# A change to a kernel

A Trainium2 kernel in raw Bass. Each change is traced through the code before it is run; then its result is given, and at the end why.

## The inputs

From the reference program:

~~~python
kernel_name = 'mk_recurrent_d1_jaxref_r8_8d5eb6'
~~~

The reference program's inputs, by name, type and shape:

~~~text
L0_attn_hidden_states: float32 [2, 1024, 512]
L0_attn_W_in: float32 [2048, 512]
L0_attn_conv_w: float32 [1024, 4]
L0_attn_conv_b: float32 [1024]
L0_attn_W_x: float32 [64, 1024]
L0_attn_W_dt: float32 [1024, 32]
L0_attn_b_dt: float32 [1024]
L0_attn_A_log: float32 [1024, 16]
L0_attn_D: float32 [1024]
L0_attn_W_out: float32 [512, 1024]
L0_ffn_gate_w: float32 [512, 8]
L0_ffn_expert_w: float32 [8, 512, 512]
~~~

## The kernel

This version passes the check below. Parts that the changes do not touch are left out, as marked.

~~~python
from contextlib import ExitStack
import concourse.bass as bass
from concourse import mybir
F32 = mybir.dt.float32
I32 = mybir.dt.int32
ALU = mybir.AluOpType
ACT = mybir.ActivationFunctionType
AX_X = mybir.AxisListType.X
P = 128
BATCH, SEQ, H = 2, 1024, 512
D_IN, N, K, R, E = 1024, 16, 4, 32, 8
TOK = BATCH * SEQ
TC = 512
NCH = TOK // TC
PER_ROW = SEQ // TC
NT = D_IN // P
HK = H // P
TT = TC // P
NG = 4
NQ = N // NG
CH = P // NG
NR = P // CH
UNITS = NR * NQ
SSM = R + 2 * N
# ... lines 25 to 27 left out
TILES = NCH * NT
# ... lines 29 to 34 left out
RT = SEQ // P
SLOTS = 2 * RT + E - 1
ROWS = SLOTS * P
CONSTS = 2 * P + SLOTS + RT + P + BATCH * (E + 1)
FOUR_QUADS = (4, 6, 20, 22)
POOL_QUADS = {n: (0, 1, 2, 3) if n in FOUR_QUADS else (0, 1, 2) for n in range(TILES) if 2 <= n % (PER_ROW * NT) < 14}
# ... lines 41 to 47 stand in the diff
def act_turns(k):
    return sum(j not in VECTOR_TURNS for j in range(k))
# ... lines 50 to 55 left out
def slots_at(c, t):
    return SLOT_STEPS[c // PER_ROW].get(NT * (c % PER_ROW) + t, (None, None))
# ... lines 58 to 63 left out
def on_pool(m):
    return m % NQ in POOL_QUADS.get(m // NQ, ())
def dve_pairs(m):
    return m - pool_pairs(m)
def kept_states(m):
    c, rest = divmod(m, NQ * NT)
# ... lines 70 to 76 stand in the diff
        def ps(name, *shape):
            return ctx.enter_context(nc.psum_tensor(name, [P, *shape], F32))
        def sem(name):
            return ctx.enter_context(nc.semaphore(name))
        xnT = sb("xnT", 2, HK, TC)
        w_out = sb("w_out", NT, H)
        drive = sb("drive", RING, NR, TC)
        rep = sb("rep", 2, NR, 2, TC)
        w_ring = sb("w_ring", 2, HK, H)
# ... lines 86 to 89 left out
        mean_w = sb("mean_w", SSM)
        eps = sb("eps", 1)
        xy = sb("xy", 2, NT, TC)
        gate = sb("gate", TC)
        moe = sb("moe", TT, H)
# ... lines 95 to 97 left out
        no_halo = sb("no_halo", K - 1)
        t_e, t_w, t_l = sb("t_e", TC), sb("t_w", TC), sb("t_l", TC)
        dtu = sb("dtu", 2, TC)
        dt, u = dtu[:, 0, :], dtu[:, 1, :]
        dt_in = sb("dt_in", TC)
# ... lines 103 to 121 stand in the diff
        stats, mv = stats.rearrange("p (k f) -> p k f", f=6), mv.rearrange("p (k f) -> p k f", f=2)
        nv, nl, nr, nt_ = (spare[1][:, 128 + 16 * k:144 + 16 * k] for k in range(4))
        logit = spare[2][:, 0:128].rearrange("p (t e) -> p t e", e=E)
# ... lines 125 to 131 left out
        before, ones, slot_no = consts[:, 0:P], consts[:, P:2 * P], consts[:, 2 * P:2 * P + SLOTS]
        steps = consts[:, 2 * P + SLOTS:2 * P + SLOTS + RT]
        goes_on = consts[:, 2 * P + SLOTS + RT:2 * P + SLOTS + RT + P]
        row_on = consts[:, 2 * P + SLOTS + RT + P:]
# ... lines 136 to 146 stand in the diff
        tiles, tile1 = (f_ps[:, lo:lo + BATCH * (E + 1)].rearrange("p (b e) -> p b e", e=E + 1) for lo in (160, 192))
        row_ps, e_no = f_ps[:, 224:256], f_ps[:, 256:256 + BATCH * SLOTS]
        rank = x_ps[:, 0:P].rearrange("p (t e) -> p t e", e=E)
        first, second = x_ps[:, P:2 * P], x_ps[:, 2 * P:3 * P]
        picks = x_ps[:, P:3 * P].rearrange("p (k s) -> p k s", k=2)
        m1, r1 = x_ps[:, 3 * P:3 * P + 16], x_ps[:, 3 * P + 16:3 * P + 32]
        def x_bank(j):
            return (x_ps[:, :], sc[:, 2, :], sc[:, 3, :])[j % 3] if j < NT else x_ps[:, :]
        def padded(j):
            if j >= NT or j % 3 == 0:
                return x_pad[:, :]
# ... lines 158 to 165 stand in the diff
            return (x_ps[:, :], dt_ps[:, :], f_ps[:, :], sc[:, 0, :])[i]
        def gate_bank(c, t):
            return x_ps if t == NT - 1 and c < NCH - 1 else dt_ps
# ... lines 169 to 180 left out
        def turns_done(eng, count):
            eng.wait_ge(tr_ev, act_turns(count))
            if vector_turns(count):
                eng.wait_ge(tr_dv, vector_turns(count))
        def xn_part(c, h):
            return xnT[:, c, h, :] if c < 2 else later_xnT[:, c - 2, h, :]
        s_const = sem("s_const")
# ... lines 188 to 197 left out
        s_rep = [[sem(f"s_rep{a}_{h}") for h in range(2)] for a in range(2)]
        s_wo = sem("s_wo")
        s_stage, s_xnT = sem("s_stage"), sem("s_xnT")
        s_ev, s_keep, s_s = sem("s_ev"), sem("s_keep"), sem("s_s")
        s_res = [sem(f"s_res{c}") for c in range(NCH)]
        s_out = [sem(f"s_out{i}") for i in range(TT)]
# ... lines 204 to 211 left out
        lgT_mm, lgT_ok, lg_mm = sem("lgT_mm"), sem("lgT_ok"), sem("lg_mm")
# ... lines 213 to 226 stand in the diff
        conv_ok, x_ok = sem("conv_ok"), sem("x_ok")
# ... lines 228 to 250 left out
        def low_done(eng, m):
            if on_pool(m):
                eng.wait_ge(pool_ok, pool_pairs(m + 1))
            else:
                eng.wait_ge(low_ok, dve_pairs(m + 1))
        def drives_done(eng, count):
            eng.wait_ge(drive_ok, count)
        def rep_landed(eng, k):
            for h in range(2):
                eng.wait_ge(s_rep[k % 2][h], REP // 2 * (k // 2 + 1))
        @block.sync
        def _(sp):
            for i in range(TT // 2):
                sp.dma_start(x_in[:, i, :], x_t[i]).then_inc(s_x0[i], 16)
            sp.dma_start(x_w[:, :, :].rearrange("p t (k m) -> p t k m", k=HK),
# ... lines 266 to 272 stand in the diff
                for i in range(TT):
# ... lines 274 to 281 left out
                sp.dma_start(w_x[:, :, :], wx_in[j % NT]).then_inc(s_wx, 16)
# ... lines 283 to 292 stand in the diff
            def stage_xnT():
# ... lines 294 to 304 stand in the diff
                if j >= 2:
                    sp.wait_ge(f_mm, SLOTS * b + j - 1)
                row = sp.value_load(e_row[0:1, SLOTS * b + j:SLOTS * b + j + 1], min_val=0, max_val=P * (E - 1))
                sp.dma_start(w_ring[:, j % 2, :, :], w_rows[bass.ds(row, P), :, :]).then_inc(s_wr[j % 2], 16)
            def load_xnT(c):
                sp.wait_ge(g_mm, NT * (c - 1))
                sp.wait_ge(s_stage, 16 * (NCH - 2))
                sp.dma_start(xnT[:, c % 2, :, :], xnT_rows[c - 2]).then_inc(s_xnT, 16)
            def spread(k):
# ... lines 314 to 317 left out
                for r in range(NR):
                    rows = rep_rows[k % 2, CH * r:CH * (r + 1), :].rearrange("c (o f) -> c o f", o=1)
                    sp.dma_start(rep[:, k % 2, r, :, :].rearrange("p k t -> p (k t)"),
                                 rows.broadcast_to([CH, NG, 2 * TC])).then_inc(s_rep[k % 2][r // 2], 16)
            def store_rows(c):
                sp.wait_ge(dtin_ok, c + 1)
                sp.dma_start(bc_dram[c], dt_in[R:R + 2 * N, :]).then_inc(s_bc0, 16)
            def spread_rows(c, q, k, dst, done):
                rows = bc_dram[c, k:k + N, :].rearrange("(o g q) t -> q o g t", o=1, q=NQ)[q]
                sp.dma_start(dst[:, q, :], rows.broadcast_to([CH, NG, TC])).then_inc(done[q], 16)
# ... lines 328 to 339 left out
            def store(c, i):
# ... lines 341 to 345 left out
                sp.dma_start(out_t[k], first_rows(c, i)).then_inc(s_out[i], 16)
            def load_kept(c):
                b = c // PER_ROW
                sp.wait_ge(f_mm, SLOTS * (b + 1))
                sp.wait_ge(s_keep, 16 * TT * (b + 1))
                sp.dma_start(w_ring[:, 0, :, :], s_rows[b].rearrange("(i p) h -> p i h", p=P)).then_inc(s_s, 16)
            def load_residual(c):
                rows = x[TC * c:TC * (c + 1), :].rearrange("(i p) h -> p i h", p=P)
                if c == NCH - 1:
                    sp.wait_ge(g_mm, NT * c)
                    sp.dma_start(xnT[:, 0, :, :], rows).then_inc(s_res[c], 16)
# ... lines 357 to 359 left out
                sp.dma_start(w_ring[:, 1, :, :], rows).then_inc(s_res[c], 16)
            store_rows(0)
            spread_b(0, 0)
            sp.wait_ge(s_xn, 16 * 16)
            sp.wait_ge(tr_mm, 16)
            spread(0)
            spread_c(0, 0)
# ... lines 367 to 378 stand in the diff
                if not even and t == NT - 2:
# ... lines 380 to 393 left out
                if n + 1 < TILES:
                    spread(n + 1)
                    load_w_g(n + 1)
                if even and t == 1:
# ... lines 398 to 412 stand in the diff
                    spread_c(c + 1, 1)
                if late_x(c, t) is not None:
                    load_w_x(NT * (c + 1) + late_x(c, t) + 1)
# ... lines 416 to 421 stand in the diff
                        store(c - 1, i)
                if c and even and t == 2:
# ... lines 424 to 427 left out
            for i in range(TT):
                sp.wait_ge(s_out[i], 16 * NCH)
        @block.gpsimd
        def _(pool):
            pool.memset(ident_i[:, :], 0.0).then_inc(id_zero, 1)
# ... lines 433 to 485 stand in the diff
                    return
# ... lines 487 to 493 left out
                pool.tensor_tensor(drive[:, m % RING, :, :], rep[:, n % 2, :, 1, :],
                                   b_all[:, q:q + 1, :].broadcast_to([P, NR, TC]), ALU.mult).then_inc(drive_ok, 1)
            def low_products(m):
# ... lines 497 to 501 left out
                if c % PER_ROW < PER_ROW - 1:
                    pool.wait_ge(state_ok, kept_states(m) + 1)
                if t == 0:
# ... lines 505 to 515 stand in the diff
                for i in range(lo, hi):
                    pool.wait_ge(moe_ok, TT * c + i + 1)
                    pool.tensor_tensor(moe[:, i, :], w_ring[:, 0, i, :], moe[:, i, :], ALU.mult).then_inc(kept_mul, 1)
            def add_residual(c, i):
# ... lines 520 to 525 left out
                pool.tensor_tensor(moe[:, i, :], moe[:, i, :], residual(c, i), ALU.add).then_inc(o_add, 1)
# ... lines 527 to 534 left out
            for h in range(2):
                pool.wait_ge(s_rep[0][h], REP // 2)
                pool.tensor_tensor(drive[:, 0, 2 * h:2 * h + 2, :], rep[:, 0, 2 * h:2 * h + 2, 1, :],
                                   b_all[:, 0:1, :].broadcast_to([P, 2, TC]), ALU.mult).then_inc(drive_ok if h else first_half, 1)
            drives(1)
# ... lines 540 to 572 stand in the diff
                if chunk_end:
# ... lines 574 to 584 stand in the diff
                    add_residual(c - 1, 3)
# ... lines 586 to 592 stand in the diff
                    add_residual(c - 1, 1)
# ... lines 594 to 600 stand in the diff
            for i in range(TT // 2, TT):
# ... lines 602 to 607 left out
            def copy_transposed(tiles):
                for k in tiles:
                    act.wait_ge(tr_mm, k + 1)
                    act.copy(*turned(k)).then_inc(tr_ev, 1)
            def copy_x(j):
# ... lines 613 to 618 left out
                act.activation(padded(j)[:, 0:K - 1], pad, ACT.Copy).then_inc(pad_ok, 1)
                act.wait_ge(x_mm, j + 1)
                act.copy(padded(j)[:, K - 1:], x_bank(j)).then_inc(x_ev, 1)
# ... lines 622 to 625 left out
                act.activation(halo[:, t, :], padded(j)[:, TC:TC + K - 1], ACT.Copy).then_inc(halo_ok, 1)
            def silu_x(j):
                c, t = divmod(j, NT)
                act.wait_ge(conv_ok, j + 1)
                act.activation(xy[:, c % 2, t, :], xy[:, c % 2, t, :], ACT.Silu).then_inc(x_ok, 1)
            act.wait_ge(ln_v, 1)
# ... lines 632 to 638 stand in the diff
            act.wait_ge(ln_v, 2)
            link(act.activation(nl[:, TT:], nv[:, TT:], ACT.Ln))
            act.activation(nr[:, TT:], nl[:, TT:], ACT.Exp, scale=-0.5).then_inc(ln_r, 1)
# ... lines 642 to 651 left out
            def exponent(k):
# ... lines 653 to 657 left out
                act.activation(t_e[:, :], t_e[:, :], ACT.Exp, scale=-1.0).then_inc(exp_ok, 1)
                if pe_log(k):
                    act.activation(dt_ps[:, :], dt_ps[:, :], ACT.Relu).then_inc(relu_ok, 1)
            def logarithm(k):
# ... lines 662 to 664 left out
                if pe_log(k):
                    act.wait_ge(w_ok, k + 1 + pe_logs(k))
                    act.activation(t_w[:, :], t_w[:, :], ACT.Identity, scale=-1.0, bias=1.0).then_inc(w_ok, 1)
# ... lines 668 to 670 left out
            def keep_dt(k):
# ... lines 672 to 674 left out
                act.copy(dt, dt_ps[:, :]).then_inc(dt_cp, 1)
            def keep_states(m, h):
# ... lines 677 to 680 left out
                lo = column(t, q, 2 * h)
# ... lines 682 to 685 left out
                act.activation(state[:, lo:lo + 2], last, ACT.Copy).then_inc(state_ok, 1)
            def decays(m, h):
# ... lines 688 to 703 left out
                for r in (2 * h, 2 * h + 1):
                    lo = column(t, q, r)
                    act.activation(sc[:, r, :], rep[:, n % 2, r, 0, :], ACT.Exp,
                                   scale=a_neg[:, lo:lo + 1]).then_inc(decay_ok, 1)
            def copy_slot_T(b, j):
                if j is None:
                    return
                m = SLOTS * b + j
# ... lines 712 to 719 stand in the diff
                    return
                m = SLOTS * b + j
# ... lines 722 to 729 stand in the diff
                    return
                m = SLOTS * b + j
                act.wait_ge(f_ev, m + 1)
                act.dma_start(slot_rows[b][P * j:P * (j + 1), :], y_slot[:, :]).then_inc(s_ys, 16)
            def copy_out(c, i):
                act.wait_ge(o_mm, TT * c + i + 1)
                if c:
                    act.wait_ge(s_out[i], 16 * c)
                act.copy(moe[:, i, :], x_ps[:, :]).then_inc(s_ev, 1)
            def store_out(c, i):
                b = c // PER_ROW
                act.wait_ge(s_ev, TT * b + i + 1)
                act.dma_start(s_rows[b][P * i:P * (i + 1), :], moe[:, i, :]).then_inc(s_keep, 16)
            def keep_rows(k):
                act.wait_ge(dt_cp, k + 1)
                act.wait_ge(dt_ok, k + 1)
                if k >= 2:
                    rep_landed(act, k - 2)
                act.dma_start(rep_rows[k % 2], dtu[:, :, :].rearrange("p k t -> p (k t)")).then_inc(s_dtu, 16)
            def diagonal(n):
                if n:
                    act.wait_ge(skip_mm, n)
                act.activation(diag[:, :], ident[:, :], ACT.Copy, scale=dsk[:, n % NT:n % NT + 1]).then_inc(diag_ok, 1)
            def silu_gate(n):
                c, t = divmod(n, NT)
                act.wait_ge(g_mm, n + 1)
# ... lines 756 to 776 stand in the diff
                if c:
                    act.wait_ge(dt_ok, NT * c)
                act.activation(t_e[0:SSM, :], ssm_bank(c)[0:SSM, :], ACT.Square).then_inc(sq_ok, 1)
            def rms_root(c):
                act.wait_ge(mean_mm, c + 1)
                link(act.activation(t_w[0:SSM, :], mean_bank(c)[0:SSM, :], ACT.Ln, bias=eps[0:SSM, 0:1]))
                act.activation(t_w[0:SSM, :], t_w[0:SSM, :], ACT.Exp, scale=-0.5).then_inc(ssm_r, 1)
# ... lines 784 to 789 left out
            act.copy(logit_T[:, :], f_ps[:, :]).then_inc(lgT_ok, 1)
# ... lines 791 to 798 left out
            for n in range(TILES):
                c, t = divmod(n, NT)
                m = NQ * n
                b, even = c // PER_ROW, c % PER_ROW == 0
                first_slot, second_slot = slots_at(c, t)
# ... lines 804 to 809 left out
                if chunk_end:
# ... lines 811 to 818 stand in the diff
                diagonal(n)
# ... lines 820 to 843 left out
                if not even and t == NT - 1:
                    act.preload_act_table_set(SILU)
                    silu_moe(c - 1, 0, TT)
                    act.preload_act_table_set(LNEXP)
                copy_slot_y(b, first_slot)
# ... lines 849 to 855 stand in the diff
                decays(m + 3, 1)
                if not even and t in (0, 1):
                    copy_out(c - 1, 2 * t)
                if not even and t in (0, 1):
                    store_out(c - 1, 2 * t)
                if rms_tile:
# ... lines 862 to 871 stand in the diff
        @block.vector
        def _(dve):
# ... lines 874 to 895 left out
            def variances(lo, hi):
# ... lines 897 to 901 left out
                dve.tensor_scalar(nv[:, lo:hi], mv[:, lo:hi, 1], LN_EPS, None, ALU.add).then_inc(ln_v, 1)
# ... lines 903 to 917 left out
            def route_ranks():
# ... lines 919 to 927 left out
                for f in range(E - 1):
                    dve.tensor_tensor(beats[:, :, f, f + 1:], logit[:, :, f + 1:],
                                      logit[:, :, f:f + 1].broadcast_to([P, 16, E - 1 - f]), ALU.is_gt).then_inc(dve_link, 1)
# ... lines 931 to 943 left out
            def route_rows():
# ... lines 945 to 949 left out
                for to in (tile0, tile1):
                    dve.tensor_tensor_scan(to.rearrange("p b e -> p (b e)"), row_on, tiles.rearrange("p b e -> p (b e)"), 0.0,
                                           ALU.mult, ALU.add).then_inc(dve_link, 1)
# ... lines 953 to 1016 left out
            def times_x(k):
# ... lines 1018 to 1025 left out
                dve.tensor_tensor(u, dt_ps[:, :], xy[:, c % 2, t, :], ALU.mult).then_inc(dt_ok, 1)
# ... lines 1027 to 1034 left out
            def scans(m, h):
# ... lines 1036 to 1044 left out
                for r in (2 * h, 2 * h + 1):
                    lo = column(t, q, r)
                    to = drive[:, m % RING, r, :] if h == 0 and on_pool(m) else sc[:, r, :]
                    dve.wait_ge(decay_ok, NR * m + r + 1)
                    dve.tensor_tensor_scan(to, sc[:, r, :], drive[:, m % RING, r, :],
                                           state[:, lo:lo + 1] if follows else 0.0,
                                           ALU.mult, ALU.add).then_inc(scan_ok, 1)
# ... lines 1052 to 1067 left out
            def gate_tile(n):
                c, t = divmod(n, NT)
# ... lines 1070 to 1081 stand in the diff
                dve.wait_ge(moe_ok, k + 1)
                dve.tensor_tensor(first_rows(c, i), out_bank(c, i), first_rows(c, i), ALU.mult).then_inc(o_mul, 1)
            def add_residual_last(i):
                c = NCH - 1
                dve.wait_ge(o_mul, TT * (c // PER_ROW) + i + 1)
                dve.wait_ge(s_res[c], 16)
                dve.tensor_tensor(first_rows(c, i), first_rows(c, i), residual(c, i), ALU.add).then_inc(last_add, 1)
# ... lines 1089 to 1108 left out
            for n in range(TILES):
# ... lines 1110 to 1114 left out
                even = c % PER_ROW == 0
# ... lines 1116 to 1145 left out
                elif n + 2 < TILES and not pe_log(n + 2):
                    step_sizes(n + 2)
# ... lines 1148 to 1154 stand in the diff
                add_residual_last(i - 1)
            add_residual_last(TT - 1)
        @block.tensor
        def _(pe):
# ... lines 1159 to 1191 left out
            def next_x(j):
# ... lines 1193 to 1195 left out
                if j == NT:
                    pe.wait_ge(prob_ok, 1)
                if t == 0:
# ... lines 1199 to 1201 left out
                    if c >= 2 and c % PER_ROW == 0:
                        pe.wait_ge(s_ev, TT * (c // PER_ROW))
                    elif c >= 2:
                        pe.wait_ge(o_mul, TT * (c // PER_ROW))
# ... lines 1206 to 1211 left out
            def means_of(c):
                pe.wait_ge(sq_ok, c + 1)
                pe.wait_ge(x_ok, NT * (c + 1))
                pe.matmul(mean_bank(c)[0:SSM, :], mean_w[0:SSM, :], t_e[0:SSM, :], start=True, stop=True).then_inc(mean_mm, 1)
# ... lines 1216 to 1235 left out
            def gate_in(n):
# ... lines 1237 to 1242 left out
                else:
                    pe.wait_ge(dt_ok, min(n + 2, TILES))
                    pe.wait_ge(dt_cp, min(n + 2, TILES))
# ... lines 1246 to 1249 left out
            def turn_slot(b, j):
# ... lines 1251 to 1253 left out
                pe.wait_ge(s_gx[m % 2], 16 * (m // 2 + 1))
# ... lines 1255 to 1260 left out
                last.then_inc(xt_mm, 1)
# ... lines 1262 to 1272 left out
            def skip(n):
# ... lines 1274 to 1277 left out
                pe.matmul(y_ps[:, :], diag[:, :], xy[:, c % 2, t, :], start=True, stop=False).then_inc(skip_mm, 1)
# ... lines 1279 to 1285 left out
            def out_tile(c, i, lo=0, hi=NT):
# ... lines 1287 to 1289 left out
                pe.wait_ge(gated, NT * c + hi)
                if c % PER_ROW == 0 and lo == 0:
                    if i == 0:
                        pe.wait_ge(g_ok, NT * (c + 1))
                    else:
                        pe.wait_ge(s_ev, TT * b + i)
                elif c % PER_ROW and c < NCH - 1:
                    if i == 0:
                        pe.wait_ge(g_ok, NT * (c + 1))
                    elif i == 1:
                        pe.wait_ge(f_ev, SLOTS * (b + 1))
                    else:
                        pe.wait_ge(o_mul, TT * b + i - 1)
                elif c == NCH - 1 and lo == 0:
                    if i == 0:
                        pe.wait_ge(s_ev, TT * (b + 1))
                    elif i == 1:
                        pe.wait_ge(g_ok, TILES)
                    elif i == 2:
                        pe.wait_ge(f_ev, SLOTS * (b + 1))
# ... lines 1310 to 1322 left out
            for t in range(NT):
                if t >= 3:
# ... lines 1325 to 1331 stand in the diff
                add_ssm(0, t)
# ... lines 1333 to 1346 left out
            for n in range(TILES):
                c, t = divmod(n, NT)
                m = NQ * n
                b, even = c // PER_ROW, c % PER_ROW == 0
                first_slot, second_slot = slots_at(c, t)
# ... lines 1352 to 1415 left out
def kernel(**inputs):
# ... lines 1417 to 1427 left out
    mean_w = np.zeros((SSM, SSM), f)
    for lo, count in ((0, R), (R, N), (R + N, N)):
# ... lines 1430 to 1439 left out
    w_out = v["W_out"].T.reshape(2, HK, P, H).transpose(0, 2, 1, 3)
    arrays = {
# ... lines 1442 to 1446 left out
        "wring": np.concatenate([experts, w_out]),
        "gate_w": gate_w.reshape(HK, P, CH).transpose(1, 0, 2),
        "means": mean_w,
        "a_log": v["A_log"].reshape(NT, NR, CH, NG, NQ).transpose(2, 3, 0, 4, 1).reshape(P, NT * UNITS),
# ... lines 1451 to 1457 stand in the diff
    nc = bacc.Bacc("TRN2", target_bir_lowering=False, num_devices=1)
    aps = [nc.dram_tensor(k, a.shape, I32 if a.dtype == np.int32 else F32, kind="ExternalInput").ap()
           for k, a in arrays.items()]
    bc = nc.dram_tensor("bc_rows", (NCH, 2 * N, TC), F32, kind="Internal").ap()
# ... lines 1462 to 1471 stand in the diff
~~~

## The check

Each version is built for the chip and then run in the instruction-level simulator with its race detector on. The run must end, and the outputs must be finite and agree with the reference within bounds. A version can fail by a data race, a semaphore race, a deadlock, NaN or inf, wrong values, a read of memory that it has not written, or a refusal by the build. The simulator fills memory that was never written with NaN and refuses most reads of bytes that still belong to an earlier tile.

## Change 1, to the kernel above

~~~diff
--- before.py
+++ after.py
@@ -41,7 +41,10 @@
 POOL_QUADS[15], POOL_QUADS[30] = (0, 1), (0,)
 SLOT_STEPS = ({2: (0, 1), 3: (2, 3), 4: (4, 5), 5: (6, 7), 6: (8, 9), 7: (10, 11), 8: (12, None), 9: (13, 14), 10: (15, 16), 11: (17, 18), 12: (19, 20), 13: (21, 22)},
               {2: (None, 0), 3: (1, 2), 4: (3, 4), 5: (5, 6), 6: (7, 8), 7: (9, 10), 8: (11, 12), 9: (13, 14), 10: (15, 16), 11: (17, 18), 12: (19, 20), 13: (21, 22)})
-LATE_PUTS = [(2, 0), (2, 2), (11, 2), (12, 0), (12, 2), (13, 0), (13, 2), (13, 3)]
+CLEARS = {n: (4 * (n - 1), min(4 * n, SLOTS)) for n in range(1, 7)}
+TAKES = [6, 7, 8, 9, 10, 11, 12, 13]
+PUTS = {(0, 3): (0, 3), (1, 0): (3, 6), (1, 1): (6, 8)}
+PUTS.update({(n + (n < 13), 0 if n < 13 else 3): (RT + i, RT + i + 1) for i, n in enumerate(TAKES)})
 VECTOR_LOG = (0, 1, 2, 3, 4, 5, 7, 8, 10, 11, 12, 16, 17, 18, 19, 21, 23, 24, 26, 27, 28, 29, 31)
 EARLY_X = {3: 1, 4: 3, 5: 5, 6: 7}
 LATE_X = {2: 0, 3: 2, 4: 4, 5: 6}
@@ -70,7 +73,7 @@
     kept = 2 * NQ * NT * ((c + 1) // 2)
     return kept + (2 * rest if c % PER_ROW < PER_ROW - 1 else 0)
 def scan_moe(nc, x, wx_in, wg_in, wdt_in, wxp, wring, gate_w, means, a_log, conv_w, conv_b, d_skip,
-             token_ids, route_consts, bc_dram, rep_rows, xn_rows, xnT_rows, order, slot_rows, s_rows, out):
+             route_consts, bc_dram, rep_rows, xn_rows, xnT_rows, slot_x, slot_rows, s_rows, out):
     with ExitStack() as ctx:
         def sb(name, *shape, dtype=F32):
             return ctx.enter_context(nc.sbuf_tensor(name, [P, *shape], dtype))
@@ -103,19 +106,17 @@
         x_slot = sb("x_slot", 2, H)
         xT_slot = sb("xT_slot", HK, P)
         y_slot = sb("y_slot", H)
-        res = sb("res", H)
+        zeros = sb("zeros", H)
         state = sb("state", NT * UNITS)
         a_neg = sb("a_neg", NT * UNITS)
         cw, cb, dsk = sb("cw", NT * K), sb("cb", NT), sb("dsk", NT)
         ident = sb("ident", P)
         stack = sb("stack", CH)
         diag = sb("diag", P)
-        tok_ids = sb("tok_ids", 16, dtype=I32)
         rows = sb("rows", 2 * 16, dtype=I32)
         row1, row2 = rows[:, 0:16], rows[:, 16:32]
         p1, p2 = sb("p1", 16), sb("p2", 16)
         e_row = sb("e_row", BATCH * SLOTS, dtype=I32)
-        slot_tok = sb("slot_tok", BATCH * SLOTS, dtype=I32)
         w_gate = x_slot[:, 1, 0:HK * CH].rearrange("p (k e) -> p k e", k=HK)
         spare = [moe[:, i, :] for i in range(TT)]
         ident_i, stats, mv = spare[0][:, 0:P], spare[1][:, 0:96], spare[1][:, 96:128]
@@ -136,11 +137,10 @@
         e_both = spare[1][:, 416:448].rearrange("p (k t) -> p k t", k=2)
         e1, e2 = e_both[:, 0, :], e_both[:, 1, :]
         over = spare[2][:, 256:384].rearrange("p (g j) -> p g j", j=RT)
-        logit_T, past = res, res[:, 0:BATCH * SLOTS * (E - 1)].rearrange("p (b j e) -> p b j e", j=SLOTS, e=E - 1)
+        logit_T, past = x_slot[:, 0, :], x_slot[:, 0, 0:BATCH * SLOTS * (E - 1)].rearrange("p (b j e) -> p b j e", j=SLOTS, e=E - 1)
         x_in = rep[:, :, :, :, :].rearrange("p a r k t -> p (a r k) t")
         x_w = drive[:, 0:2, :, :].rearrange("p s r t -> p (s r) t")
         later_xnT = xy[:, 1, :, :].rearrange("p (c k) t -> p c k t", k=HK)
-        pair_buf = [x_slot[:, 0, :], xT_slot[:, :, :].rearrange("p k m -> p (k m)"), y_slot[:, :], res[:, :]]
         sc = ps("sc_ps", NR, TC)
         y_ps, x_ps, dt_ps, f_ps = ps("y_ps", TC), ps("x_ps", TC), ps("dt_ps", TC), ps("f_ps", TC)
         pos, count = f_ps[:, 0:P], f_ps[:, P:P + BATCH * E]
@@ -158,8 +158,10 @@
             return drive[:, 1 + j % 3, 0:2, :].rearrange("p r t -> p (r t)")[:, 0:TC + K - 1]
         def first_rows(c, i):
             return moe[:, i, :] if c < NCH - 1 else xy[:, 0, i, :]
-        def second_rows(c, i):
-            return pair_buf[i] if c < NCH - 1 else xy[:, 0, TT + i, :]
+        def staged(k, s):
+            if k < RT:
+                return w_ring[:, k // HK, k % HK, :] if s else w_out[:, k, :]
+            return moe[:, 2 * (k % 2) + s, :]
         def out_bank(c, i):
             if c < NCH - 1:
                 return x_ps[:, :] if i % 2 == 0 else f_ps[:, :]
@@ -213,14 +215,14 @@
         lg_d, lg_e = sem("lg_d"), sem("lg_e")
         pick_ok, pos_mm = sem("pick_ok"), sem("pos_mm")
         slot_ok, prob_ok = sem("slot_ok"), sem("prob_ok")
-        tok_zero = sem("tok_zero")
-        s_zero, s_xn = sem("s_zero"), sem("s_xn")
-        s_scat, s_list = [sem(f"s_scat{b}") for b in range(BATCH)], sem("s_list")
+        zero_ok = sem("zero_ok")
+        s_zero, s_xn = [sem(f"s_zero{b}") for b in range(BATCH)], sem("s_xn")
+        s_take, s_scat = [sem(f"s_take{s}") for s in range(3)], [sem(f"s_scat{b}") for b in range(BATCH)]
         s_gx = [sem(f"s_gx{s}") for s in range(2)]
         xt_mm, xt_ev = sem("xt_mm"), sem("xt_ev")
         s_ys = sem("s_ys")
         s_pair = [sem(f"s_pair{i}") for i in range(TT)]
-        scaled, comb_ok, comb_last = sem("scaled"), sem("comb_ok"), sem("comb_last")
+        scaled = sem("scaled")
         diag_ok, skip_mm = sem("diag_ok"), sem("skip_mm")
         x_mm, x_ev = sem("x_mm"), sem("x_ev")
         pad_ok, tap_ok, halo_ok = sem("pad_ok"), sem("tap_ok"), sem("halo_ok")
@@ -266,7 +268,7 @@
                          wx_in.rearrange("t p k m -> p t k m")).then_inc(s_xw, 16)
             for dst, src in ((a_neg[:, :], a_log), (w_ssm[:, :, :], wxp), (w_gate, gate_w),
                              (cw[:, :], conv_w), (cb[:, :], conv_b), (dsk[:, :], d_skip),
-                             (mean_w[0:SSM, :], means), (tok_ids[:, :], token_ids),
+                             (mean_w[0:SSM, :], means),
                              (consts[:, :], route_consts)):
                 sp.dma_start(dst, src).then_inc(s_const, 16)
             for g in range(1, NCH):
@@ -283,10 +285,11 @@
             load_w_g(0)
             sp.dma_start(w_dt[:, :, :], wdt_in.rearrange("t p m -> p t m")).then_inc(s_wdt, 16)
             load_w_x(NT)
-            sp.wait_ge(tok_zero, 1)
-            for b in range(BATCH):
-                sp.dma_start(order[b].rearrange("(p j) o -> p (j o)", p=P),
-                             slot_tok[:, SLOTS * b:SLOTS * (b + 1)]).then_inc(s_zero, 16)
+            def clear_slots(b, lo, hi):
+                sp.dma_start(slot_x[b].rearrange("(p j) h -> p j h", p=P)[:, lo:hi, :],
+                             zeros[:, :].rearrange("p (o h) -> p o h", o=1).broadcast_to([P, hi - lo, H])).then_inc(s_zero[b], 16)
+            sp.wait_ge(zero_ok, 1)
+            clear_slots(0, 0, SLOTS)
             for k in range(16):
                 sp.wait_ge(xn_ok, k + 1)
                 sp.dma_start(xn_rows[P * k:P * (k + 1), :], x_in[:, k, :]).then_inc(s_xn, 16)
@@ -294,11 +297,24 @@
                 for c in range(2, NCH):
                     turns_done(sp, TT * (c + 1))
                     sp.dma_start(xnT_rows[c - 2], later_xnT[:, c - 2, :, :]).then_inc(s_stage, 16)
-            def load_order(b):
-                sp.wait_ge(s_scat[b], 16 * 2 * RT)
-                sp.dma_start(slot_tok[:, SLOTS * b:SLOTS * (b + 1)],
-                             order[b].rearrange("(j p) o -> p (j o)", p=P),
-                             allow_slow_non_contiguous=True).then_inc(s_list, 16)
+            def take_first():
+                sp.dma_start(w_out[:, :, :], xn_rows[0:P * RT, :].rearrange("(k p) h -> p k h", p=P)).then_inc(s_take[2], 16)
+            def take_rows(k):
+                if k == RT:
+                    sp.wait_ge(prob_ok, 1)
+                elif k >= RT + 2:
+                    sp.wait_ge(s_scat[1], 16 * 2 * (k - RT - 1))
+                for s in range(2):
+                    sp.dma_start(staged(k, s), xn_rows[P * k:P * (k + 1), :]).then_inc(s_take[k % 2], 16)
+            def load_slot(b, j):
+                if j >= SLOTS:
+                    return
+                m = SLOTS * b + j
+                if j == 0:
+                    sp.wait_ge(s_scat[b], 16 * 2 * RT)
+                if m >= 2:
+                    sp.wait_ge(xt_mm, m - 1)
+                sp.dma_start(x_slot[:, m % 2, :], slot_x[b][P * j:P * (j + 1), :]).then_inc(s_gx[m % 2], 16)
             def load_expert(b, j):
                 if j >= SLOTS:
                     return
@@ -367,12 +383,14 @@
             for q in range(1, NQ):
                 spread_b(0, q)
                 spread_c(0, q)
+            take_first()
             stage_xnT()
             for n in range(TILES):
                 c, t = divmod(n, NT)
                 b, even = c // PER_ROW, c % PER_ROW == 0
                 first_slot, second_slot = slots_at(c, t)
                 if n == 2:
+                    sp.wait_ge(s_scat[0], 16 * 2 * RT)
                     for half in range(2):
                         sp.dma_start(w_out[:, HK * half:HK * (half + 1), :], wring[E + half]).then_inc(s_wo, 16)
                 chunk_end = t == NT - 1 and c < NCH - 1
@@ -398,15 +416,21 @@
                     if c:
                         sp.wait_ge(kept_mul, TT * b)
                         load_residual(c - 1)
-                    load_order(b)
+                    load_slot(b, 0)
                     load_expert(b, 0)
                 if even and t == 2:
                     if c:
                         sp.wait_ge(o_add, TT * c)
+                    load_slot(b, 1)
                     load_expert(b, 1)
                 if c and t == 1 and c + 1 < NCH:
                     load_xnT(c + 1)
+                if n in CLEARS:
+                    clear_slots(1, *CLEARS[n])
+                if n in TAKES:
+                    take_rows(RT + TAKES.index(n))
                 if first_slot is not None:
+                    load_slot(b, first_slot + 2)
                     load_expert(b, first_slot + 2)
                 if chunk_end:
                     spread_b(c + 1, NQ - 1)
@@ -416,6 +440,7 @@
                 if early_x(c, t) == NT - 1 and c + 2 < NCH:
                     load_w_x(NT * (c + 2))
                 if second_slot is not None:
+                    load_slot(b, second_slot + 2)
                     load_expert(b, second_slot + 2)
                 if not even and t == NT - 1:
                     for i in range(TT):
@@ -433,53 +458,38 @@
             pool.wait_ge(id_zero, 1)
             pool.affine_select(out=ident[:, :], in_=ident_i[:, :], compare_op=ALU.not_equal, fill=1.0, base=0,
                                pattern=[[-1, P]], channel_multiplier=1).then_inc(id_ok, 1)
-            pool.memset(slot_tok[:, :], 0).then_inc(tok_zero, 1)
-            def put_in_order(b, lo, hi):
-                for k in range(RT * b + lo, RT * b + hi):
-                    for row in (row1, row2):
-                        pool.indirect_dma_start(order[b][:, :], bass.IndirectOffsetOnAxis(ap=row[:, k:k + 1], axis=0),
-                                                tok_ids[:, k:k + 1], None).then_inc(s_scat[b], 16)
-            def puts_at(n, q):
-                if n == 0:
-                    return 0, (0, 0, 3, 5)[q], (0, 3, 5, 7)[q]
-                if n == 1 and q == 0:
-                    return 0, RT - 1, RT
-                if (n, q) in LATE_PUTS:
-                    k = LATE_PUTS.index((n, q))
-                    return 1, k, k + 1
-                return 0, 0, 0
-            def gather_slot(b, j):
-                m = SLOTS * b + j
-                if m >= 2:
-                    pool.wait_ge(xt_mm, m - 1)
-                pool.indirect_dma_start(x_slot[:, m % 2, :], None, xn_rows[:, :],
-                                        bass.IndirectOffsetOnAxis(ap=slot_tok[:, m:m + 1], axis=0)).then_inc(s_gx[m % 2], 16)
-            def gather_after(b, j):
-                if j is None:
-                    return
-                if j == 0:
-                    if b:
-                        pool.wait_ge(comb_ok, TT * (PER_ROW * b - 1) + 1)
-                    pool.wait_ge(s_list, 16 * (b + 1))
-                    gather_slot(b, 0)
-                if j + 1 < SLOTS:
-                    gather_slot(b, j + 1)
-            def gather_pairs(c, lo, hi):
+            pool.memset(zeros[:, :], 0.0).then_inc(zero_ok, 1)
+            def put_rows(lo, hi):
+                for k in range(lo, hi):
+                    b = k // RT
+                    if k == 0:
+                        pool.wait_ge(slot_ok, 1)
+                    if k % RT == 0:
+                        pool.wait_ge(s_zero[b], 16 * len(CLEARS) if b else 16)
+                    pool.wait_ge(scaled, 2 * (k + 1))
+                    for s, row in enumerate((row1, row2)):
+                        pool.indirect_dma_start(slot_x[b][:, :], bass.IndirectOffsetOnAxis(ap=row[:, k:k + 1], axis=0),
+                                                staged(k, s), None).then_inc(s_scat[b], 16)
+            def gather_first(c):
                 b = c // PER_ROW
-                if lo == 0:
-                    pool.wait_ge(s_ys, 16 * SLOTS * (b + 1))
-                if lo == 0 and c < NCH - 1:
+                pool.wait_ge(s_ys, 16 * SLOTS * (b + 1))
+                if c < NCH - 1:
                     pool.wait_ge(s_keep, 16 * TT * (b + 1))
-                    pool.wait_ge(comb_ok, TT * c)
-                elif lo == 0:
+                    pool.wait_ge(s_scat[1], 16 * 2 * RT)
+                else:
                     pool.wait_ge(o_mm, TT * c)
-                for i in range(lo, hi):
-                    k = TT * c + i
+                for i in range(TT):
                     if 0 < c < NCH - 1:
                         pool.wait_ge(s_out[i], 16 * c)
-                    for dst, row in ((first_rows(c, i), row1), (second_rows(c, i), row2)):
-                        pool.indirect_dma_start(dst, None, slot_rows[b][:, :],
-                                                bass.IndirectOffsetOnAxis(ap=row[:, k:k + 1], axis=0)).then_inc(s_pair[i], 16)
+                    pool.indirect_dma_start(first_rows(c, i), None, slot_rows[b][:, :],
+                                            bass.IndirectOffsetOnAxis(ap=row1[:, TT * c + i:TT * c + i + 1], axis=0)).then_inc(s_pair[i], 16)
+            def add_second(c):
+                b = c // PER_ROW
+                for i in range(TT):
+                    pool.wait_ge(s_pair[i], 16 * (2 * c + 1))
+                    pool.indirect_dma_start(first_rows(c, i), None, slot_rows[b][:, :],
+                                            bass.IndirectOffsetOnAxis(ap=row2[:, TT * c + i:TT * c + i + 1], axis=0),
+                                            compute_op=ALU.add).then_inc(s_pair[i], 16)
             def drives(m):
                 n, q = divmod(m, NQ)
                 if n >= TILES:
@@ -505,11 +515,6 @@
                     pool.wait_ge(s_c[q], 16 * (c + 1))
                 pool.tensor_tensor(drive[:, m % RING, 0:2, :], drive[:, m % RING, 0:2, :],
                                    c_all[:, q:q + 1, :].broadcast_to([P, 2, TC]), ALU.mult).then_inc(pool_ok, 1)
-            def combine(c, lo, hi):
-                for k in range(TT * c + lo, TT * c + hi):
-                    i = k - TT * c
-                    pool.wait_ge(scaled, 2 * (k + 1))
-                    pool.tensor_tensor(moe[:, i, :], moe[:, i, :], pair_buf[i], ALU.add).then_inc(comb_ok, 1)
             def multiply_kept(c, lo, hi):
                 b = c // PER_ROW
                 pool.wait_ge(s_s, 16 * (b + 1))
@@ -540,33 +545,21 @@
             for n in range(TILES):
                 c, t = divmod(n, NT)
                 b, even = c // PER_ROW, c % PER_ROW == 0
-                first_slot, second_slot = slots_at(c, t)
                 gathers = (c and even and t == 0) or (not even and t == NT - 2)
                 out_next = (c and even and t == 1) or (not even and t == NT - 1)
                 chunk_end = t == NT - 1 and c < NCH - 1
                 drives(NQ * n + 2)
                 low_products(NQ * n)
                 if gathers:
-                    gather_pairs(c - 1, 0, 2)
-                if out_next:
-                    combine(c - 1, 0, 2)
-                if out_next and even:
-                    combine(c - 1, 2, TT)
-                put_in_order(*puts_at(n, 0))
-                gather_after(b, second_slot)
+                    gather_first(c - 1)
+                put_rows(*PUTS.get((n, 0), (0, 0)))
                 drives(NQ * n + 3)
                 low_products(NQ * n + 1)
                 if gathers:
-                    gather_pairs(c - 1, 2, TT)
-                if out_next and not even:
-                    combine(c - 1, 2, TT)
+                    add_second(c - 1)
                 if n == TILES - 1:
-                    gather_pairs(NCH - 1, 0, 2)
-                if n == 0:
-                    pool.wait_ge(slot_ok, 1)
-                    pool.wait_ge(s_const, 16 * 9)
-                    pool.wait_ge(s_zero, 16 * BATCH)
-                put_in_order(*puts_at(n, 1))
+                    gather_first(NCH - 1)
+                put_rows(*PUTS.get((n, 1), (0, 0)))
                 if chunk_end:
                     low_products(NQ * n + 2)
                 drives(NQ * n + 4)
@@ -574,11 +567,11 @@
                     low_products(NQ * n + 3)
                 else:
                     low_products(NQ * n + 2)
-                put_in_order(*puts_at(n, 2))
+                put_rows(*PUTS.get((n, 2), (0, 0)))
                 if out_next and not even:
                     multiply_kept(c - 1, 0, 2)
                 if n == TILES - 1:
-                    gather_pairs(NCH - 1, 2, TT)
+                    add_second(NCH - 1)
                 if out_next:
                     add_residual(c - 1, 0)
                 if c and even and t == 2:
@@ -586,7 +579,7 @@
                 drives(NQ * n + 5)
                 if not chunk_end:
                     low_products(NQ * n + 3)
-                put_in_order(*puts_at(n, 3))
+                put_rows(*PUTS.get((n, 3), (0, 0)))
                 if out_next and not even:
                     multiply_kept(c - 1, 2, TT)
                 if out_next:
@@ -594,7 +587,6 @@
                     add_residual(c - 1, 2)
                     if not even:
                         add_residual(c - 1, 3)
-                gather_after(b, slots_at(c, t + 1)[0] if n + 1 < TILES else None)
         @block.scalar
         def _(act):
             links = [0]
@@ -632,7 +624,7 @@
             link(act.activation(nl[:, 0:TT], nv[:, 0:TT], ACT.Ln))
             act.activation(nr[:, 0:TT], nl[:, 0:TT], ACT.Exp, scale=-0.5).then_inc(ln_r, 1)
             copy_transposed(range(TT))
-            act.wait_ge(s_const, 16 * 9)
+            act.wait_ge(s_const, 16 * 8)
             act.activation(a_neg[:, :], a_neg[:, :], ACT.Exp).then_inc(a_exp, 1)
             for t in range(4):
                 copy_x(t)
@@ -712,8 +704,6 @@
                 act.wait_ge(xt_mm, m + 1)
                 if m:
                     act.wait_ge(f_mm, m)
-                if b and j == 0:
-                    act.wait_ge(comb_ok, TT * (PER_ROW * b - 1) + 2)
                 act.copy(xT_slot[:, :, :], f_ps[:, :].rearrange("p (k t) -> p k t", k=HK)).then_inc(xt_ev, 1)
             def copy_slot_y(b, j):
                 if j is None:
@@ -722,8 +712,6 @@
                 act.wait_ge(f_mm, m + 1)
                 if m:
                     act.wait_ge(s_ys, 16 * m)
-                if b and j == 0:
-                    act.wait_ge(comb_ok, TT * (PER_ROW * b - 1) + 3)
                 act.copy(y_slot[:, :], f_ps[:, :]).then_inc(f_ev, 1)
             def store_slot(b, j):
                 if j is None:
@@ -756,21 +744,21 @@
                 if n:
                     act.wait_ge(gated, n)
                 act.activation(gate[:, :], gate_bank(c, t)[:, :], ACT.Silu).then_inc(g_ok, 1)
-            def scale_pairs(c, lo, hi):
-                if c == 0 and lo == 0:
-                    act.wait_ge(prob_ok, 1)
+            def scale_rows(lo, hi):
+                for k in range(lo, hi):
+                    if k == 0:
+                        act.wait_ge(prob_ok, 1)
+                    if k < RT:
+                        act.wait_ge(s_take[2], 16)
+                    else:
+                        act.wait_ge(s_take[k % 2], 32 * ((k - RT) // 2 + 1))
+                    for s, prob in ((1, p2), (0, p1)):
+                        act.activation(staged(k, s), staged(k, 0 if k < RT else s), ACT.Copy,
+                                       scale=prob[:, k:k + 1]).then_inc(scaled, 1)
+            def silu_moe(c, lo, hi):
                 for i in range(lo, hi):
-                    k = TT * c + i
                     act.wait_ge(s_pair[i], 16 * 2 * (c + 1))
-                    for rows, prob in ((first_rows(c, i), p1), (second_rows(c, i), p2)):
-                        act.activation(rows, rows, ACT.Copy, scale=prob[:, k:k + 1]).then_inc(scaled, 1)
-            def silu_moe(c, lo, hi):
-                if c < NCH - 1:
-                    act.wait_ge(comb_ok, TT * c + hi)
-                    rows = moe[:, lo:hi, :]
-                else:
-                    act.wait_ge(comb_last, hi)
-                    rows = xy[:, 0, lo:hi, :]
+                rows = moe[:, lo:hi, :] if c < NCH - 1 else xy[:, 0, lo:hi, :]
                 act.activation(rows, rows, ACT.Silu).then_inc(moe_ok, hi - lo)
             def rms(c):
                 act.wait_ge(ssm_mm, c + 1)
@@ -811,8 +799,6 @@
                     softplus(n + 1)
                 elif t < NT - 1:
                     keep_dt(n + 1)
-                if (c and even and t == 1) or (not even and t == NT - 1):
-                    scale_pairs(c - 1, 2, TT)
                 copy_slot_y(b, left_slot)
                 if not even and t in (1, 2):
                     copy_out(c - 1, 2 * t - 1)
@@ -849,7 +835,11 @@
                 if late is not None:
                     copy_x(NT * (c + 1) + late)
                 store_slot(b, first_slot)
+                if n == 0:
+                    scale_rows(0, 2)
                 decays(m + 3, 0)
+                if n == 0:
+                    scale_rows(2, 5)
                 copy_slot_T(b, second_slot)
                 if rms_tile:
                     rms(c + 1)
@@ -862,10 +852,11 @@
                     rms_root(c + 1)
                 elif n + 2 < TILES:
                     softplus(n + 2)
-                if (c and even and t == 0) or (not even and t == NT - 2):
-                    scale_pairs(c - 1, 0, 2)
+                if n == 0:
+                    scale_rows(5, RT)
+                if n in TAKES:
+                    scale_rows(RT + TAKES.index(n), RT + TAKES.index(n) + 1)
                 decays(m + 4, 0)
-            scale_pairs(NCH - 1, 0, TT)
             act.preload_act_table_set(SILU)
             for i in range(TT):
                 silu_moe(NCH - 1, i, i + 1)
@@ -1070,12 +1061,6 @@
                 dve.wait_ge(sum_ok, NQ * (n + 1))
                 dve.wait_ge(g_ok, n + 1)
                 dve.tensor_tensor(xy[:, c % 2, t, :], y_ps[:, :], gate[:, :], ALU.mult).then_inc(gated, 1)
-            def combine_last(lo, hi):
-                c = NCH - 1
-                for i in range(lo, hi):
-                    k = TT * c + i
-                    dve.wait_ge(scaled, 2 * (k + 1))
-                    dve.tensor_tensor(first_rows(c, i), first_rows(c, i), second_rows(c, i), ALU.add).then_inc(comb_last, 1)
             def out_tile(c, i):
                 k = TT * c + i
                 dve.wait_ge(o_mm, k + 1)
@@ -1148,7 +1133,6 @@
                 if after_odd and t == 1:
                     out_tile(c - 1, 2)
             gate_tile(TILES - 1)
-            combine_last(0, TT)
             out_tile(NCH - 1, 0)
             for i in range(1, TT):
                 out_tile(NCH - 1, i)
@@ -1325,7 +1309,7 @@
                     pe.wait_ge(conv_ok, t - 2)
                 project_x(t, lambda h: x_w[:, t, P * h:P * (h + 1)])
                 if t == 6:
-                    pe.wait_ge(s_const, 16 * 9)
+                    pe.wait_ge(s_const, 16 * 8)
                     add_ssm(0, 0)
                     add_ssm(0, 1)
             for t in range(2, 6):
@@ -1451,7 +1435,6 @@
         "conv_w": v["conv_w"].reshape(NT, P, K).transpose(1, 0, 2).reshape(P, NT * K),
         "conv_b": v["conv_b"].reshape(NT, P).T,
         "d_skip": v["D"].reshape(NT, P).T,
-        "token_ids": np.arange(TOK, dtype=np.int32).reshape(TOK // P, P).T,
         "route_consts": consts,
     }
     arrays = {k: np.ascontiguousarray(a) for k, a in arrays.items()}
@@ -1462,10 +1445,10 @@
     rep_rows = nc.dram_tensor("rep_rows", (2, P, 2 * TC), F32, kind="Internal").ap()
     xn_rows = nc.dram_tensor("xn_rows", (TOK, H), F32, kind="Internal").ap()
     xnT_rows = nc.dram_tensor("xnT_rows", (NCH - 2, P, HK, TC), F32, kind="Internal").ap()
-    order = [nc.dram_tensor(f"order{b}", (ROWS, 1), I32, kind="Internal").ap() for b in range(BATCH)]
+    slot_x = [nc.dram_tensor(f"slot_x{b}", (ROWS, H), F32, kind="Internal").ap() for b in range(BATCH)]
     slot_rows = [nc.dram_tensor(f"slot_rows{b}", (ROWS, H), F32, kind="Internal").ap() for b in range(BATCH)]
     s_rows = [nc.dram_tensor(f"s_rows{b}", (TC, H), F32, kind="Internal").ap() for b in range(BATCH)]
     out = nc.dram_tensor("out", (TOK, H), F32, kind="ExternalOutput").ap()
-    scan_moe(nc, *aps, bc, rep_rows, xn_rows, xnT_rows, order, slot_rows, s_rows, out)
+    scan_moe(nc, *aps, bc, rep_rows, xn_rows, xnT_rows, slot_x, slot_rows, s_rows, out)
     r = run_bass_kernel_spmd(nc, [arrays], core_ids=[0])
     return r.results[0]["out"].reshape(BATCH, SEQ, H)
~~~

### Trace

1. Hunks in order.
 - Constants: `LATE_PUTS` goes; `CLEARS` (n=1..6), `TAKES` (6..13) and `PUTS` arrive.
 - Buffers: `res`, `tok_ids`, `slot_tok`, `pair_buf` go; `zeros` arrives; `logit_T`/`past` move into `x_slot[:, 0, :]`.
 - `staged(k, s)`: `w_out`/`w_ring` for k<8, `moe[:, 2*(k%2)+s]` for k>=8.
 - Semaphores: `zero_ok`, `s_zero[b]`, `s_take[3]` arrive; `tok_zero`, `s_list`, `comb_ok`, `comb_last` go.
 - SP: `clear_slots`, `take_first`, `take_rows`, `load_slot`; the `w_out` reload at n==2 gains a wait.
 - Pool: `put_rows`, `gather_first`, `add_second`; `combine` and the gathers go.
 - ACT: `scale_rows` replaces `scale_pairs`; `silu_moe` waits on `s_pair`; two `comb_ok` waits go.
 - DVE: `combine_last` goes. PE: `s_const` count 8. DRAM: `slot_x` replaces `order`.

2. Does the `s_const` count fit? The tuple now holds a_neg, w_ssm, w_gate, cw, cb, dsk, mean_w, consts: 8 loads, 128. The printed waits say `16 * 8`. Other waits on it, if any, are in left-out lines.

3. Are the clears complete? SLOTS = 2*8+8-1 = 23. Batch 0 clears 0..23 in one DMA (16). Batch 1: (0,4), (4,8), (8,12), (12,16), (16,20), (20,23), six DMAs, 96. `put_rows` at k=0 waits 16 and at k=8 waits `16 * len(CLEARS)` = 96. Every row is zeroed before a scatter, and the last clear (n=6) precedes the first batch-1 put at (7, 0). The `(p j)` split against later reads by `P * j` does not matter, since the union is all 2944 rows.

4. Is scaling before the expert legitimate? `e_row` picks one H×H matrix and `copy_slot_y` copies its product unchanged, so the path is linear in the row. p*(xW) equals (p*x)W up to rounding. Unused slots hold zeros.

5. Batch 0 staging. `take_first` loads `w_out`; ACT writes `w_ring[:, k//4, k%4]` with p2, then scales `w_out[k]` in place with p1. Puts: (0,3) k=0..2, (1,0) k=3..5, (1,1) k=6,7, total 16 scatters = 256. `load_slot(b, 0)` on SP at n=1 waits `s_scat[0]` at 256 ahead of `load_expert(0, 0)`, so `w_ring` is not overwritten early. The `w_out` reload waits the same count.

6. Can that SP wait at n=1 hang? Pool reaches (1,1) after drives(6) and drives(7), which need rep of tile 1 at most, up to `drives(NQ*n+3)`, m=7, n=1. SP issued `spread(2)` before the wait. ACT scales all eight during n=0. No cycle appears in printed lines; where DVE raises `prob_ok` is left out.

7. Does moving `logit_T` to `x_slot[:, 0]` clash? `w_gate` is in `x_slot[:, 1]`, the other half. The first `load_slot(0, 0)` follows all scatters, which follow `slot_ok` and `prob_ok`. The exact readers of `past` are left out.

8. `load_slot`: m>=2 waits `xt_mm >= m-1`, so slot m-2 was transposed before its half is reloaded. PE waits `s_gx[m % 2]` at `16*(m//2+1)`; at m=23 half 1 waits 192, its twelfth load. Counts match.

9. Output gathers. `gather_first(c)` adds 16 per i, `add_second` waits `16*(2c+1)` before the accumulating DMA, and ACT waits `16*2*(c+1)`. That is the full-semaphore wait which the Trainium skill's DMA page asks for before an accumulate on the same bytes. For c<3 it waits `s_keep` and all of `s_scat[1]`, protecting `moe` from n=14 on.

10. Batch 1 staging in `moe`. Takes: n=6 k=8 into moe[0],[1]; n=7 k=9 into moe[2],[3]; n=8 k=10 into moe[0],[1]; n=9 k=11 into moe[2],[3]; n=10 k=12; and so to n=13 k=15. Does anything else use `moe` between n=6 and n=14? On ACT: `if not even and t in (0, 1): copy_out(c - 1, 2 * t)`. With TILES=32 and NT=8, n=8 is c=1, t=0, so `copy_out(0, 0)` runs `act.copy(moe[:, i, :], x_ps[:, :])` on moe[0]. n=9 writes moe[1] and moe[2], and n=10 writes moe[3]. Each is stored by `store_out` into `s_rows[0]`.

11. Does `copy_out(0, i)` wait for staging? Its waits are `o_mm` at i+1 and, only `if c:`, `s_out`. For c=0 there is just `o_mm`, whose PE chain (`gated`) does not, at i=0, include completion of the put of k=8. The put of k=8, at Pool (7,0), reads moe[0]; its completion shows only in `s_scat[1]`, which ACT never waits on.

12. Does the take wait for the copy or store? `take_rows(10)` waits `s_scat[1] >= 32` (16*2*(10-8-1)). It has no wait on `s_ev` or `s_keep`. So SP's DMA write of moe[0] at n=8, ACT's copy into moe[0] at n=8, and `store_out`'s read of moe[0] are mutually unordered. Could some indirect order rescue it? If the take lands first, the copy destroys k=10 before `scale_rows(10, 11)` at the end of ACT's n=8 body. If the copy comes first, the take may overwrite the rows while the store DMA reads them. `scale_rows` closes nothing here, because `scale_rows(10, 11)` waits on `s_take` only after the copy. The same holds at n=9 for k=11 against `copy_out(0, 2)`.

13. The old version left `moe` free here: its batch-1 scatters read `tok_ids`, and gathers into `moe` began at n=14 behind `s_keep`.

14. One more doubt: `s_scat[1] >= 32` at take 10 may be reached while the k=9 scatters (Pool at (8,0)) are also in flight. Increments of two outstanding DMAs could mix, since the skill's DMA page says shared semaphores in flight can fill one another's count. Nothing holds k=9's put until take 10's wait passes. This is a possible semaphore complaint, at the same tile.

15. Weighing: the `moe` overlap is present in every schedule, as no semaphore joins staging DMAs to `copy_out`/`store_out`; wrong rows would follow from it, but the detector should meet unordered accesses first. The mixed `s_scat` count ranks second. The forecast is a data race on `moe` around tiles 7 to 10.

Verdict before the run: it fails with a data race (chance of passing: 6 in 100).

### Result

The version failed with a semaphore race.

~~~text
SemaphoreRace: SP (I-505) waits for semaphore $174 s_scat1 >= 32, which can be met by Pool (I-1610) (incremented it to 16), Pool (I-1613) (incremented it to 32) and also by Pool (I-1639) (incremented it to 48), Pool (I-1642) (incremented it to 64): on hardware the wait may pass after either.
~~~

## Trying a fix

Step 14 names the message's fault: take 10 waits for 32, but k=8 supplies 16 and 32 while k=9 may supply 48 and 64 unordered. Steps 10 to 12 name the next one, on `moe`. Parity semaphores and a gap in `TAKES` around the kept copies cure both.

~~~diff
--- before.py
+++ after.py
@@ -42,6 +42,6 @@
 SLOT_STEPS = ({2: (0, 1), 3: (2, 3), 4: (4, 5), 5: (6, 7), 6: (8, 9), 7: (10, 11), 8: (12, None), 9: (13, 14), 10: (15, 16), 11: (17, 18), 12: (19, 20), 13: (21, 22)},
               {2: (None, 0), 3: (1, 2), 4: (3, 4), 5: (5, 6), 6: (7, 8), 7: (9, 10), 8: (11, 12), 9: (13, 14), 10: (15, 16), 11: (17, 18), 12: (19, 20), 13: (21, 22)})
-CLEARS = {n: (4 * (n - 1), min(4 * n, SLOTS)) for n in range(1, 7)}
-TAKES = [6, 7, 8, 9, 10, 11, 12, 13]
+CLEARS = {n: (12 * (n - 1), min(12 * n, SLOTS)) for n in range(1, 3)}
+TAKES = [2, 3, 4, 5, 6, 11, 12, 13]
 PUTS = {(0, 3): (0, 3), (1, 0): (3, 6), (1, 1): (6, 8)}
 PUTS.update({(n + (n < 13), 0 if n < 13 else 3): (RT + i, RT + i + 1) for i, n in enumerate(TAKES)})
@@ -218,5 +218,5 @@
         zero_ok = sem("zero_ok")
         s_zero, s_xn = [sem(f"s_zero{b}") for b in range(BATCH)], sem("s_xn")
-        s_take, s_scat = [sem(f"s_take{s}") for s in range(3)], [sem(f"s_scat{b}") for b in range(BATCH)]
+        s_take, s_scat = [sem(f"s_take{s}") for s in range(3)], [sem(f"s_scat{b}") for b in range(3)]
         s_gx = [sem(f"s_gx{s}") for s in range(2)]
         xt_mm, xt_ev = sem("xt_mm"), sem("xt_ev")
@@ -304,5 +304,7 @@
                     sp.wait_ge(prob_ok, 1)
                 elif k >= RT + 2:
-                    sp.wait_ge(s_scat[1], 16 * 2 * (k - RT - 1))
+                    sp.wait_ge(s_scat[1 + k % 2], 32 * ((k - RT) // 2))
+                if k == RT + 5:
+                    sp.wait_ge(s_keep, 16 * TT)
                 for s in range(2):
                     sp.dma_start(staged(k, s), xn_rows[P * k:P * (k + 1), :]).then_inc(s_take[k % 2], 16)
@@ -312,5 +314,9 @@
                 m = SLOTS * b + j
                 if j == 0:
-                    sp.wait_ge(s_scat[b], 16 * 2 * RT)
+                    if b:
+                        sp.wait_ge(s_scat[1], 16 * RT)
+                        sp.wait_ge(s_scat[2], 16 * RT)
+                    else:
+                        sp.wait_ge(s_scat[0], 16 * 2 * RT)
                 if m >= 2:
                     sp.wait_ge(xt_mm, m - 1)
@@ -470,5 +476,5 @@
                     for s, row in enumerate((row1, row2)):
                         pool.indirect_dma_start(slot_x[b][:, :], bass.IndirectOffsetOnAxis(ap=row[:, k:k + 1], axis=0),
-                                                staged(k, s), None).then_inc(s_scat[b], 16)
+                                                staged(k, s), None).then_inc(s_scat[1 + k % 2 if b else 0], 16)
             def gather_first(c):
                 b = c // PER_ROW
@@ -476,5 +482,6 @@
                 if c < NCH - 1:
                     pool.wait_ge(s_keep, 16 * TT * (b + 1))
-                    pool.wait_ge(s_scat[1], 16 * 2 * RT)
+                    pool.wait_ge(s_scat[1], 16 * RT)
+                    pool.wait_ge(s_scat[2], 16 * RT)
                 else:
                     pool.wait_ge(o_mm, TT * c)
@@ -721,4 +728,7 @@
                 act.dma_start(slot_rows[b][P * j:P * (j + 1), :], y_slot[:, :]).then_inc(s_ys, 16)
             def copy_out(c, i):
+                if c == 0 and i == 0:
+                    act.wait_ge(s_scat[1], 96)
+                    act.wait_ge(s_scat[2], 64)
                 act.wait_ge(o_mm, TT * c + i + 1)
                 if c:
~~~

Each parity's next scatter follows the take that waited for the previous one, so every count is exact. Five puts finish before `copy_out(0, 0)`; the sixth take waits for all four kept stores. The two clears precede the put at tile 3. The risks are a left-out user of `moe` around tiles 2 to 6, a wait cycle near tile 11, and one more semaphore. Other new lines of the change may still hide a fault. Chance of passing: 66 in 100.

The patched version failed with a semaphore race.

~~~text
SemaphoreRace: Activation (I-4979) waits for semaphore $181 s_pair0 >= 96, which can be met by Pool (I-2180) (incremented it to 96) and also by Pool (I-2207) (incremented it to 112): on hardware the wait may pass after either.
~~~

### A second try, on top of the first

The first fault is gone: `s_scat1` and `moe` are no longer named, and another line of the change shows. ACT's `silu_moe(2, 0, TT)` waits for `s_pair[0]` at 16 * 2 * 3 = 96, which `add_second(2)` reaches. At tile 31 Pool's `gather_first(3)` adds 16, giving 112; it is held by `s_ys` and `o_mm` alone, neither of which follows that wait or the DMA behind 96. `combine`, which the change removed, had waited on `scaled` in Pool before that gather, and so followed the counts. Chunks 1 and 2 have their `s_out` wait, chunk 3 none. The repair orders each gather after the earlier chunk's two increments: Pool waits for `s_pair[i]` at 32 * c, for all four i.

~~~diff
--- before.py
+++ after.py
@@ -489,4 +489,6 @@
                     if 0 < c < NCH - 1:
                         pool.wait_ge(s_out[i], 16 * c)
+                    if c:
+                        pool.wait_ge(s_pair[i], 16 * 2 * c)
                     pool.indirect_dma_start(first_rows(c, i), None, slot_rows[b][:, :],
                                             bass.IndirectOffsetOnAxis(ap=row1[:, TT * c + i:TT * c + i + 1], axis=0)).then_inc(s_pair[i], 16)
~~~

An increment ordered after those that a wait counted is safe, so 112 can no longer stand in for 96, and the same holds for the other three `s_pair` semaphores. Pool issued `add_second(2)` a tile earlier, so the new wait depends only on DMAs already issued and closes no cycle. What remains is a fault that this one hid, in the last chunk's rows or in the final values. Chance of passing: 80 in 100.

The patched version passed the check.

The pass bears out both semaphore causes. The moves of `TAKES` and `CLEARS` and the new `copy_out` waits rest on the printed `moe` overlap, which no run named or tested alone; the patched version was not run on a chip. The second try says that `moe` is "no longer named", but no message had named it; only `s_scat1` had been. Whether a left-out line uses `moe` around tiles 2 to 6 cannot be read in the printed code. The patches also add waits: `copy_out(0, 0)` waits for five puts and take k=13 for four kept stores. At chunks 1 and 2 the `s_pair` wait stands beside the `s_out` wait, whose link back to `s_pair` runs partly through left-out lines.

## Why change 1 failed

The Trainium skill's DMA page gives the rule: a count that different DMAs in flight can fill does not show which has landed. A later increment is safe if it follows the wait or the increments counted. The old `scaled` waits in `combine` gave that order between chunks. On a chip an early pass could let the take overwrite rows that a scatter still reads; no run shows that damage.

The trace in hindsight. Step 14 reached the fault with the right wait and count, but hedged it as "a possible semaphore complaint". Step 15 then set it second, assuming "the detector should meet unordered accesses first". The printed SP code tells against that for the pairs with take 10: its DMA stands behind the ambiguous wait. The put of k=8 against `copy_out(0, 0)` does not depend on that wait; that it would be reported later was only likely beforehand.

The `moe` overlap of steps 10 to 12 stands in the printed code, though no message names it. Step 12 goes too far in calling all three accesses mutually unordered: `store_out` waits for `s_ev`, so it follows `copy_out`, and it is later takes and the scatters' reads that are unordered against those two. Step 15 goes too far in saying that no semaphore joins the staging DMAs to `copy_out`: the takes of k=8 and k=9 come before it, because `scale_rows` waits for `s_take` earlier on ACT. The patched version keeps the overlap out by timing the takes round the copies and by waits in both directions.

Step 9 closed `s_pair` too soon. It checked the counts within one chunk, but not whether the next chunk's gather could add to them while ACT still waited. The second message confirms that race.

To carry over. When DMAs of successive blocks share a semaphore, check for each partial-count wait whether the next block's DMA can be issued before that wait passes and before the counted DMAs have landed; if it can, the shared semaphore is a fault of its own, to be ranked by when its wait is reached, likely ahead of accesses that stand behind it.
